# A change to a kernel

A Trainium2 kernel in Tile for eight cores. Each change is traced through the code before it is run; then its result is given, and at the end why.

## The inputs

From the reference program:

~~~python
kernel_name = 'mk_macaron_d1_jaxref_r2_fcdcc5'
_drawn_inputs = setup_float32
def setup_float32(seed: int=0):
    np.random.seed(seed)
    _w = jnp.asarray
    def _L0_attn_setup():
        import jax, jax.numpy as jnp
        import numpy as np
        import math
        B, T, D, H = (2, 1024, 512, 16)
        DH = D // H
        def _rope_tensor(t, dh):
            pos = jnp.arange(t, dtype=jnp.float32)
            angles = pos[:, None] / 10000.0 ** (jnp.arange(0, dh, 2, dtype=jnp.float32) / dh)
            rope = jnp.stack([jnp.cos(angles), jnp.sin(angles)], axis=-1).reshape(t, dh)
            return rope
        def _rotate(x):
            return jnp.stack([-x[..., 1::2], x[..., 0::2]], axis=-1).reshape(x.shape)
        key = jax.random.key(0)
        k1, k2, k3 = jax.random.split(key, 3)
        x = jax.random.normal(k1, (B, T, D), dtype=jnp.float32)
        Wqkv = jax.random.normal(k2, (3 * D, D), dtype=jnp.float32) * 0.02
        bqkv = jnp.zeros((3 * D,), dtype=jnp.float32)
        Wproj = jax.random.normal(k3, (D, D), dtype=jnp.float32) * 0.02
        bproj = jnp.zeros((D,), dtype=jnp.float32)
        return {'x': x, 'Wqkv': Wqkv, 'bqkv': bqkv, 'Wproj': Wproj, 'bproj': bproj}
    _L0_attn_in = _L0_attn_setup()
    def _L0_ffn_setup():
        import jax, jax.numpy as jnp
        import numpy as np
        D_MODEL = 512
        M = 64
        INNER = 16
        key = jax.random.key(0)
        ks = jax.random.split(key, 9)
        def init(k, shape, fan_in):
            bound = 1.0 / np.sqrt(fan_in)
            return jax.random.uniform(k, shape, jnp.float32, -bound, bound)
        x = jax.random.normal(ks[0], (16, 2048, D_MODEL), dtype=jnp.float32)
        Win = init(ks[1], (D_MODEL, M), D_MODEL)
        bin_ = init(ks[2], (M,), D_MODEL)
        W1 = init(ks[3], (M, INNER), 1)
        b1 = init(ks[4], (M, INNER), 1)
        W2 = init(ks[5], (M, INNER), INNER)
        b2 = init(ks[6], (M,), INNER)
        Wout = init(ks[7], (M, D_MODEL), M)
        bout = init(ks[8], (D_MODEL,), M)
        return {'x': x, 'Win': Win, 'bin_': bin_, 'W1': W1, 'b1': b1, 'W2': W2, 'b2': b2, 'Wout': Wout, 'bout': bout}
    _L0_ffn_in = _L0_ffn_setup()
    _d = {'L0_attn_x': _L0_attn_in['x'], 'L0_attn_Wqkv': _L0_attn_in['Wqkv'], 'L0_attn_bqkv': _L0_attn_in['bqkv'], 'L0_attn_Wproj': _L0_attn_in['Wproj'], 'L0_attn_bproj': _L0_attn_in['bproj'], 'L0_ffn_Win': _L0_ffn_in['Win'], 'L0_ffn_bin_': _L0_ffn_in['bin_'], 'L0_ffn_W1': _L0_ffn_in['W1'], 'L0_ffn_b1': _L0_ffn_in['b1'], 'L0_ffn_W2': _L0_ffn_in['W2'], 'L0_ffn_b2': _L0_ffn_in['b2'], 'L0_ffn_Wout': _L0_ffn_in['Wout'], 'L0_ffn_bout': _L0_ffn_in['bout']}
    _x0 = _d['L0_attn_x']
    _d['L0_attn_x'] = jax.random.normal(jax.random.fold_in(jax.random.key(0), 1), (4, 2048, 512), dtype=_x0.dtype)
    del _x0
    return _d
def setup_float32(seed=0):
    import zlib
    import numpy as np
    out = dict(_drawn_inputs(seed))
    spreads = {'L0_attn_bqkv': (0.0, 0.1), 'L0_attn_bproj': (0.0, 0.1)}
    factors = {'L0_ffn_bin_': 8.0}
    for name, (base, spread) in spreads.items():
        noise = np.random.default_rng([zlib.crc32(name.encode()), seed]).standard_normal(out[name].shape)
        drawn = base * np.exp(spread * noise) if base else spread * noise
        out[name] = jnp.asarray(drawn.astype(out[name].dtype))
    for name, factor in factors.items():
        out[name] = (out[name] * factor).astype(out[name].dtype)
    return out
def setup_inputs():
    return {k: jnp.asarray(v).astype(jnp.bfloat16) for k, v in setup_float32(0).items()}
~~~

## The kernel

This version passes the check below. Lines that stand in the diff are not repeated here, as marked.

~~~python
import ml_dtypes
import numpy as np
from concourse import mybir
from concourse.libnrt import (
    TRN2_NUM_CORES_PER_NODE,
    PhysicalAddress,
    get_dma_mask_from_physical,
    logical_to_physical_core_id,
)
F32 = mybir.dt.float32
BF16 = mybir.dt.bfloat16
ACT = mybir.ActivationFunctionType
OP = mybir.AluOpType
POOL = mybir.EngineType.Pool
D = 512
H = 16
DH = 32
NG = 4
NQ = 4
CW = 256
LT = 1024
VW = 33
S_BUFS = 3
W_BUFS = 1
def input_shard_spec():
    return {"L0_attn_x": (("core_a", "core_b"), None, None)}
def _tables():
    d = np.arange(DH)
    c = np.arange(LT)
    rope = np.zeros((2, 128, 2, LT), np.float32)
    mask = np.zeros((2, 128, 2, 64), np.float32)
    i = np.arange(64)
    for r in range(2):
        t = 128 * (c // 64) + 64 * r + c % 64
        ang = t[None, :] / 10000.0 ** ((d - d % 2)[:, None] / DH)
        tab = np.where((d % 2)[:, None] == 0, np.cos(ang), np.sin(ang))
        rope[r, :, 0] = np.tile(tab, (4, 1))
        rope[r, :, 1] = np.tile(1.0 - tab, (4, 1))
        own = (i[:, None] <= i[None, :]).astype(np.float32)
        other = np.full((64, 64), float(r))
        mask[r, 0:64, 0], mask[r, 64:128, 0] = other, own
        mask[r, 0:64, 1], mask[r, 64:128, 1] = own, other
    rot = np.zeros((128, 128), np.float32)
    for k in range(0, 128, 2):
        rot[k + 1, k] = -1.0
        rot[k, k + 1] = 1.0
    ones = np.zeros((128, 128), np.float32)
    ones[0] = 1.0
    const = np.stack([np.eye(128, dtype=np.float32), rot, ones], 1)
    return (x.astype(ml_dtypes.bfloat16) for x in (rope, mask, const))
def kernel(tc, ins, outs):
    nc = tc.nc
    ins = {k: v[tuple(slice(None) for _ in v.shape)] for k, v in ins.items()}
    x_in = ins["L0_attn_x"]
    out = outs[0][:, :, :]
    rope_np, mask_np, const_np = _tables()
    rope_d = nc.inline_tensor(rope_np, name="rope_tab")
    mask_d = nc.inline_tensor(mask_np, name="mask_tab")
    const_d = nc.inline_tensor(const_np, name="const_tab")
    nc.scalar.preload_act_table_set("natural_log_exp_and_others")
    from contextlib import ExitStack
    with ExitStack() as es:
        cp = es.enter_context(tc.sbuf_pool(name="cp", bufs=1))
        wp = es.enter_context(tc.sbuf_pool(name="wp", bufs=2))
        early_stack = ExitStack()
        ep = early_stack.enter_context(tc.sbuf_pool(name="ep", bufs=1))
        ps_e = early_stack.enter_context(tc.psum_pool(name="ps_e", bufs=8))
        krecv = [cp.tile([128, NG, CW], BF16, name=f"krecv{q}") for q in range(NQ)]
        vE = [cp.tile([128, 2, H * VW], BF16, name=f"vE{q}") for q in range(NQ)]
        vO = [cp.tile([128, 2, H * VW], BF16, name=f"vO{q}") for q in range(NQ)]
        recv = [
            nc.dram_tensor(f"recv{q}", [4, 512, D], BF16)[:, :, :] for q in range(NQ)
        ]
        shared = [t[:] for t in (*krecv, *vE, *vO)] + recv
        cc = es.enter_context(
            tc.collective(
                replica_groups=[list(range(8))], shared_outs=shared, sems=2 * NQ
            )
# ... lines 79 to 90 stand in the diff
        xall = cp.tile([128, NQ, 2, D], BF16, name="xall")
        xt = [xall[:, q] for q in range(NQ)]
        win = cp.tile([128, 4, 128], BF16, name="win")
        w1 = cp.tile([64, 16], BF16, name="w1")
        w2r = cp.tile([8, 128], BF16, name="w2r")
        brow = ep.tile([1, 1792], BF16, name="brow")
        exw = cp.tile([128, 8 * 128], BF16, name="exw")
        gw = cp.tile([128, 8, 128], BF16, name="gw")
        wout = cp.tile([128, D], BF16, name="wout")
        bprow = cp.tile([128, D], BF16, name="bprow")
        wq_sb = ep.tile([128, 12, D], BF16, name="wq_sb")
        wpr_sb = ep.tile([128, 4, D], BF16, name="wpr_sb")
        rope = cp.tile([128, 2, LT], BF16, name="rope")
        mask = cp.tile([128, 2, 64], BF16, name="mask")
        eps = cp.tile([128, 1], F32, name="eps")
        def load_x(lo, hi):
            for a in range(2):
                nc.sync.dma_start(
                    out=xall[64 * a : 64 * a + 64].rearrange("p q j d -> p (q j) d")[
                        :, 2 * lo : 2 * hi
                    ],
                    in_=xv[bass_ds(r, 1), a, :, 2 * lo : 2 * hi].rearrange(
# ... lines 113 to 156 stand in the diff
        nc.sync.dma_start(out=bprow[0:1, :], in_=ins["L0_attn_bproj"].unsqueeze(0))
        nc.gpsimd.affine_select(
            exw[0:64, :].rearrange("p (m i) -> p m i", i=16),
            w1[:].unsqueeze(1).broadcast_to([64, 64, 16]),
            pattern=[[-1, 64], [0, 16]],
            compare_op=OP.is_equal,
            fill=0.0,
            base=0,
            channel_multiplier=1,
        )
        nc.gpsimd.dma_start(
            out=exw[64:65, :], in_=ins["L0_ffn_b1"].flatten().unsqueeze(0)
        )
        nc.vector.tensor_scalar(wout[:], wout[:], 0.5, None, op0=OP.mult)
        w2p = ps_e.tile([128, 8], BF16, name="wk")
        nc.tensor.transpose(w2p[:], w2r[:], ident[0:8, 0:8])
        w2c = cp.tile([128, 8], BF16, name="w2c")
        nc.vector.tensor_copy(w2c[:], w2p[:])
        nc.gpsimd.affine_select(
            gw[:, :, 0:64],
            w2c[:].unsqueeze(2).broadcast_to([128, 8, 64]),
            pattern=[[128, 8], [-16, 64]],
            compare_op=OP.is_ge,
            fill=0.0,
            base=0,
            channel_multiplier=1,
        )
        nc.gpsimd.affine_select(
            gw[:, :, 0:64],
            gw[:, :, 0:64],
            pattern=[[-128, 8], [16, 64]],
            compare_op=OP.is_ge,
            fill=0.0,
            base=15,
            channel_multiplier=-1,
        )
# ... lines 193 to 207 stand in the diff
            if early[0] and flip[0] % 2:
                nc.scalar.copy(dst, src)
            else:
                nc.vector.tensor_copy(dst, src)
        pb = bank()
        for k in range(2):
            nc.tensor.matmul(
                pb[:, k : k + 1], lhsT=brow[:, 1536 + 128 * k : 1664 + 128 * k],
                rhs=onesrow[0:1, 0:1], start=True, stop=True, skip_group_check=True,
            )
        bias_f = cp.tile([128, 2], F32, name="bias_f")
        nc.vector.tensor_copy(bias_f[:], pb[:, 0:2])
        bias_s, bias_g = bias_f[:, 0:1], bias_f[:, 1:2]
        bqk = cp.tile([128, 2, NG], F32, name="bqk")
        bv = cp.tile([128, H, DH], BF16, name="bv")
        wt = cp.tile([128, 3, 4, D], BF16, name="wt")
        wpt = cp.tile([128, 4, D], BF16, name="wpt")
        def biases():
            pb = bank()
            for k in range(8):
                nc.tensor.matmul(
                    pb[:, k : k + 1], lhsT=brow[:, 128 * k : 128 * k + 128],
# ... lines 230 to 243 stand in the diff
                    p = bank(BF16)
                    for e in range(3):
                        nc.tensor.transpose(
                            p[:, 128 * e : 128 * e + 128],
# ... lines 248 to 260 stand in the diff
                for k in range(4):
                    nc.tensor.transpose(
                        p[:, 128 * k : 128 * k + 128],
                        wpr_sb[:, k, 128 * kd : 128 * kd + 128],
# ... lines 265 to 302 stand in the diff
                    p[:, 0:CW], lhsT=win[:, kd, :], rhs=xT[:, kd, :],
# ... lines 304 to 351 stand in the diff
        vown = [cp.tile([128, 2, H, VW], BF16, name=f"vown{q}") for q in range(NQ)]
        kall = [cp.tile([128, NG, 4, 128], BF16, name=f"kall{q}") for q in range(NQ)]
        for q in range(NQ):
# ... lines 355 to 419 stand in the diff
            kdst = krecv[q][:].rearrange("p g c -> p (g c)")
            vsrc = vown[q][:].rearrange("p j h e -> p (j h e)")
            for arm in tc.SwitchCoreId([POOL], n=NODE):
                peer = int(arm) ^ 1
                pa = PhysicalAddress.from_phys(peer)
                m = get_dma_mask_from_physical(int(arm), peer)
                for dst, src in (
                    (kdst, ksrc),
                    (vE[q][64:128].rearrange("p j e -> p (j e)"), vsrc[0:64]),
                    (vO[q][0:64].rearrange("p j e -> p (j e)"), vsrc[64:128]),
                ):
                    cc.remote_dma(
                        dst, src, remote_sem=cc.sems[q], pid=pa.pnc, routing_id=pa.rid,
                        dma_engine_mask=m,
                    )
            nc.sync.dma_start(
                out=vE[q][0:64].rearrange("p j e -> p (j e)"), in_=vsrc[0:64]
            )
            nc.sync.dma_start(
                out=vO[q][64:128].rearrange("p j e -> p (j e)"), in_=vsrc[64:128]
            )
        def kcopy(q, own):
            for a in range(2):
                dst = kall[q][:].rearrange("p g (j a) s -> p g j a s", a=2)[:, :, :, a]
                src = kT[q] if own else krecv[q]
                src = src[:].rearrange("p g (j a i) -> p g j a i", j=2, a=2)[:, :, :, a]
                lo = 64 * (a if own else 1 - a)
                nc.vector.tensor_copy(dst[:, :, :, lo : lo + 64], src)
        def arrive(q):
            cc.wait_inc(
                cc.sems[q], 48, acquire=[krecv[q][:], vE[q][:], vO[q][:]]
            )
            kcopy(q, False)
        SC = DH ** -0.5
        pidx = [0]
        def units(q):
            res = []
            for i in range(2 * q):
                res.append([(2 * i, 0, 256, 0), (2 * i + 1, 0, 256, 256)])
            m = 4 * q
            res.append([(m + 1, 64, 192, 0), (m, 0, 256, 192)])
            res.append([(m + 3, 192, 64, 0), (m + 2, 128, 128, 64)])
            return res
        ysb = {}
        rden = {}
# ... lines 465 to 471 stand in the diff
            tiles = [late["s"].tile([128, 2, 512], F32, name="sc") for _ in range(2)]
            for m, c0, w, off in u:
                for h in range(4):
                    nc.tensor.matmul(
                        tiles[h // 2][:, h % 2, off : off + w],
                        lhsT=kall[m // 4][32 * h : 32 * h + 32, g, m % 4, :],
# ... lines 478 to 483 stand in the diff
                    tiles[pr][:, :, 0:width], ACT.Exp, scale=SC,
                )
            if u[0][0] >= 4 * q:
                b = u[1][3]
                dia = pt[:, :, 64 : 64 + 2 * b].rearrange("p h (b c) -> p h b c", b=2)
                dia = dia[:, :, :, 0:64]
                nc.gpsimd.tensor_tensor(
                    dia, dia, mask[:].unsqueeze(1).broadcast_to([128, 4, 2, 64]),
                    op=OP.mult,
                )
            return pt
        accs = {}
        def values(q, g, ui, us, pt):
            u = us[ui]
            if ui == 0:
                accs[0] = late["a"].tile([128, 2, 4, VW], F32, name="acc")
                accs[1] = set()
            acc, first = accs[0], accs[1]
            n_last = {}
            for vi, v in enumerate(us):
                for si, (m, c0, w, off) in enumerate(v):
                    for tt in range(2):
                        if c0 < 128 * tt + 128:
                            n_last[tt] = (vi, si)
            for si, (m, c0, w, off) in enumerate(u):
                for tt in range(2):
                    lo = 128 * tt - c0
                    if lo + 128 <= 0:
                        continue
                    for h in range(4):
                        if lo >= 0:
                            st = pt[:, h, 64 + off + lo : 64 + off + lo + 128]
                        else:
                            st = pt[:, h, 0:128]
                        nc.tensor.matmul(
                            acc[:, tt, h, :], lhsT=st, rhs=vblock(m, 4 * g + h),
                            start=tt not in first, stop=n_last[tt] == (ui, si),
                            skip_group_check=True,
                        )
                    first.add(tt)
            if ui == len(us) - 1:
                rd = rden[q][:, g]
                nc.vector.reciprocal(rd, acc[:, :, :, 32:33])
                nc.vector.tensor_tensor(
                    ysb[q][:].rearrange("p t (h d) -> p t h d", h=H)[
                        :, :, 4 * g : 4 * g + 4, :
                    ],
# ... lines 531 to 570 stand in the diff
        ov = out.rearrange("b (q j a w i) d -> b w q a i j d", q=NQ, j=2, a=2, w=2, i=64)
        def gather(q, o):
            sem = cc.sems[NQ + q]
            for arm in tc.SwitchCoreId([POOL], n=4 * NODE):
                me = int(arm) % NODE
                first = arm.logical - arm.logical % 8
                rank = arm.logical % 8
                peer = logical_to_physical_core_id(first, arm.node_id_4, trn_type="TRN2") % NODE
                if rank:
                    pa = PhysicalAddress.from_phys(peer)
                    dst = recv[q][rank // 2].rearrange(
                        "(j a w i) d -> w a i j d", j=2, a=2, w=2
                    )[rank % 2]
                    for a in range(2):
                        cc.remote_dma(
                            dst[a], o[64 * a : 64 * a + 64], remote_sem=sem, pid=pa.pnc,
                            routing_id=pa.rid, dma_engine_mask=masks8(me, peer),
                        )
                else:
                    cc.wait_inc(sem, 7 * 16, acquire=[recv[q]])
            with tc.If(pid == 0):
                part = recv[q][0].rearrange("(j a w i) d -> w a i j d", j=2, a=2, w=2)[1]
                for a in range(2):
                    pa_ = slice(64 * a, 64 * a + 64)
                    nc.sync.dma_start(out=ov[0, 0, q, a], in_=o[pa_])
                nc.sync.dma_start(
                    out=out[1:4, 512 * q : 512 * q + 512, :], in_=recv[q][1:4]
                )
                for a in range(2):
                    nc.sync.dma_start(out=ov[0, 1, q, a], in_=part[a])
        def masks8(a, b):
            m, n = get_dma_mask_from_physical(a, b), 0
            for e in range(16):
                if m >> e & 1:
                    n += 1
                    if n > 8:
                        m &= ~(1 << e)
            return m
        for q in range(NQ):
            ysb[q] = cp.tile([128, 2, D], BF16, name=f"ysb{q}")
            rden[q] = cp.tile([128, NG, 2, 4, 1], F32, name=f"rden{q}")
        x1T = {}
# ... lines 613 to 621 stand in the diff
            kcopy(q, True)
# ... lines 623 to 629 stand in the diff
        def prework(q):
            yield from prework_a(q)
            yield from prework_k(q)
            yield from prework_q(q)
        def chain(*gens):
            for gen in gens:
                yield from gen
        def together(*gens):
            gens = list(gens)
            while gens:
                for gen in list(gens):
                    try:
# ... lines 642 to 666 stand in the diff
            nc.gpsimd.memset(t[:, :, 0:64], 0.0)
        steps = []
        for q in range(NQ):
            us = units(q)
# ... lines 671 to 709 stand in the diff
~~~

## The check

Each version is built for the chip and then run in the instruction-level simulator with its race detector on. The run must end, and the outputs must be finite and agree with the reference within bounds. A version can fail by a data race, a semaphore race, a deadlock, NaN or inf, wrong values, a read of memory that it has not written, or a refusal by the build. The simulator fills memory that was never written with NaN and refuses most reads of bytes that still belong to an earlier tile. Tile gives a tile its slot at its first write; tiles of one tag take their slots in the order in which the code first writes them, while other ready work may be reordered; a deadlock over slots is found when the kernel is built.

## Change 1, to the kernel above

~~~diff
--- before.py
+++ after.py
@@ -79,12 +79,6 @@
         )
         pid = nc.sync.partition_id()
         r = pid % 2
-        ENG = mybir.EngineType
-        es.enter_context(
-            tc.manual_schedule(
-                engines={ENG.PE, ENG.Activation, ENG.DVE, ENG.Pool, ENG.SP}
-            )
-        )
         const = cp.tile([128, 3, 128], BF16, name="const")
         ident, rotp, onesrow = const[:, 0, :], const[:, 1, :], const[:, 2, :]
         xv = x_in[0].rearrange("(n a w i) d -> w a i n d", n=2 * NQ, a=2, w=2, i=64)
@@ -113,44 +107,44 @@
                         "w i n d -> (w i) n d"
                     ),
                 )
+        nc.vector.memset(wout[:], 0.0)
         nc.vector.memset(brow[:, 1536:1792], 0.0)
         nc.vector.memset(brow[:, 1600:1601], 1.0)
         nc.vector.memset(brow[:, 1728:1729], 1.0)
-        nc.vector.memset(wout[:], 0.0)
         nc.vector.memset(exw[:], 0.0)
         nc.vector.memset(gw[:], 0.0)
         nc.vector.memset(win[:, :, 64:128], 0.0)
         nc.vector.memset(eps[:], 1e-5)
         nc.vector.memset(bprow[:], 0.0)
+        load_x(0, 1)
         nc.scalar.dma_start(out=const[:], in_=const_d[:, :, :])
         nc.scalar.dma_start(
             out=win[:, :, 0:64],
             in_=ins["L0_ffn_Win"].rearrange("(k p) m -> p k m", p=128),
         )
-        load_x(0, 1)
         nc.gpsimd.dma_start(out=w1[:], in_=ins["L0_ffn_W1"])
         nc.gpsimd.dma_start(
             out=w2r[:], in_=ins["L0_ffn_W2"].flatten().rearrange("(k p) -> k p", p=128)
         )
         nc.gpsimd.dma_start(out=brow[:, 1536:1600], in_=ins["L0_ffn_bin_"].unsqueeze(0))
         nc.gpsimd.dma_start(out=brow[:, 1664:1728], in_=ins["L0_ffn_b2"].unsqueeze(0))
-        nc.gpsimd.dma_start(out=wout[0:64, :], in_=ins["L0_ffn_Wout"])
-        nc.gpsimd.dma_start(out=wout[64:65, :], in_=ins["L0_ffn_bout"].unsqueeze(0))
+        nc.scalar.dma_start(out=wout[0:64, :], in_=ins["L0_ffn_Wout"])
+        nc.scalar.dma_start(out=wout[64:65, :], in_=ins["L0_ffn_bout"].unsqueeze(0))
         wqv = ins["L0_attn_Wqkv"].rearrange("(k p) d -> p k d", p=128)
+        load_x(1, 2)
         nc.sync.dma_start(out=wq_sb[:, 0:6], in_=wqv[:, 0:6])
-        load_x(1, 2)
+        nc.sync.dma_start(
+            out=brow[:, 0:1536].rearrange("o (c n d) -> o c n d", c=3, d=DH),
+            in_=ins["L0_attn_bqkv"].rearrange("(n c d) -> c n d", c=3, d=DH).unsqueeze(0),
+        )
         nc.sync.dma_start(out=wq_sb[:, 6:12], in_=wqv[:, 6:12])
         nc.sync.dma_start(
             out=rope[:], in_=rope_d[bass_ds(r, 1)].rearrange("w p k c -> (w p) k c")
         )
         nc.sync.dma_start(
-            out=brow[:, 0:1536].rearrange("o (c n d) -> o c n d", c=3, d=DH),
-            in_=ins["L0_attn_bqkv"].rearrange("(n c d) -> c n d", c=3, d=DH).unsqueeze(0),
+            out=mask[:], in_=mask_d[bass_ds(r, 1)].rearrange("w p k c -> (w p) k c")
         )
         load_x(2, NQ)
-        nc.sync.dma_start(
-            out=mask[:], in_=mask_d[bass_ds(r, 1)].rearrange("w p k c -> (w p) k c")
-        )
         nc.sync.dma_start(
             out=wpr_sb[:], in_=ins["L0_attn_Wproj"].rearrange("(k p) d -> p k d", p=128)
         )
@@ -193,15 +187,11 @@
         early = [True]
         flip = [0]
         late = {}
-        def width():
-            return 512 if early[0] else 256
         def bank(dt=F32):
+            n = 512 if dt == F32 else 1024
             if early[0]:
-                n = 512 if dt == F32 else 1024
                 return ps_e.tile([128, n], dt, name="wk")[:]
-            flip[0] += 1
-            p = late["w"][:, 256 * (flip[0] % 2) : 256 * (flip[0] % 2) + 256]
-            return p if dt == F32 else p.bitcast(dt)
+            return late["p"].tile([128, n], dt, name="wk")[:]
         def evac(dst, src):
             if early[0]:
                 flip[0] += 1
@@ -230,14 +220,14 @@
                     rhs=onesrow[0:1, 0:1], start=True, stop=True, skip_group_check=True,
                 )
             nc.vector.tensor_copy(bqk[:].rearrange("p c g -> p (c g)"), pb[:, 0:8])
-            yield
+            yield True
             pb = bank()
             nc.tensor.matmul(
                 pb[:, 0:512], lhsT=onesrow[0:1, :], rhs=brow[:, 1024:1536],
                 start=True, stop=True,
             )
             nc.scalar.copy(bv[:].rearrange("p h d -> p (h d)"), pb[:, 0:512])
-            yield
+            yield True
         def transpose_weights():
             for g in range(NG):
                 for kd in range(4):
@@ -248,13 +238,13 @@
                             wq_sb[:, 3 * g + e, 128 * kd : 128 * kd + 128],
                             ident,
                         )
-                    evac(
+                    nc.scalar.copy(
                         wt[:, :, kd, 128 * g : 128 * g + 128].rearrange(
                             "p c (h d) -> p h c d", h=4
                         ),
                         p[:, 0:384].rearrange("p (h c d) -> p h c d", h=4, c=3),
                     )
-                    yield
+                    yield True
         def transpose_wproj():
             for kd in range(4):
                 p = bank(BF16)
@@ -265,38 +255,68 @@
                         ident,
                     )
                 evac(wpt[:, kd, :], p[:, 0:512])
-                yield
-        def layernorm_t(src, xT):
+                yield True
+        def stats(src):
             st = wp.tile([128, 2, 6], F32, name="st")
             mv = wp.tile([128, 2, 2], F32, name="mv")
             rs = wp.tile([128, 2], F32, name="rs")
-            for j in range(2):
+            def tile(j):
                 nc.vector.bn_stats(st[:, j], src[:, j])
                 nc.vector.bn_aggr(mv[:, j], st[:, j])
-                yield
+            return tile, mv, rs
+        def layernorm_t(src, xT, sts=None):
+            if sts is None:
+                sts = stats(src)
+                sts[0](0)
+                sts[0](1)
+            _, mv, rs = sts
+            yield False
             nc.scalar.activation(rs[:], mv[:, :, 1], ACT.Ln, bias=eps[:])
             nc.scalar.activation(rs[:], rs[:], ACT.Exp, scale=-0.5)
+            yield False
             xh = wp.tile([128, 2, D], BF16, name="xh")
             for j in range(2):
-                nc.vector.tensor_scalar(
-                    xh[:, j], src[:, j], mv[:, j, 0:1], rs[:, j : j + 1],
-                    op0=OP.subtract, op1=OP.mult,
-                )
-            yield
+                if early[0] and j:
+                    nb = wp.tile([128, 1], F32, name="nb")
+                    nc.vector.scalar_tensor_tensor(
+                        nb[:], mv[:, j, 0:1], -1.0, rs[:, j : j + 1],
+                        op0=OP.mult, op1=OP.mult,
+                    )
+                    nc.scalar.activation(
+                        xh[:, j], src[:, j], ACT.Identity, bias=nb[:],
+                        scale=rs[:, j : j + 1],
+                    )
+                else:
+                    nc.vector.tensor_scalar(
+                        xh[:, j], src[:, j], mv[:, j, 0:1], rs[:, j : j + 1],
+                        op0=OP.subtract, op1=OP.mult,
+                    )
+            yield False
+            yield from transposed(xh, xT)
+        def transposed(xh, xT):
+            p = None
             for j in range(2):
-                p = bank(BF16)
+                if early[0] or j == 0:
+                    p = bank(BF16)
+                o = 0 if early[0] else 512 * j
                 for kd in range(4):
                     nc.tensor.transpose(
-                        p[:, 128 * kd : 128 * kd + 128],
+                        p[:, o + 128 * kd : o + 128 * kd + 128],
                         xh[:, j, 128 * kd : 128 * kd + 128],
                         ident,
                     )
-                evac(
-                    xT[:, :, 128 * j : 128 * j + 128],
-                    p[:, 0:512].rearrange("p (k c) -> p k c", k=4),
-                )
-                yield
-        def ffn(xT, res, dst):
+                if early[0]:
+                    evac(
+                        xT[:, :, 128 * j : 128 * j + 128],
+                        p[:, 0:512].rearrange("p (k c) -> p k c", k=4),
+                    )
+            if not early[0]:
+                nc.vector.tensor_copy(
+                    xT[:].rearrange("p k (j c) -> p j k c", j=2),
+                    p.rearrange("p (j k c) -> p j k c", j=2, k=4),
+                )
+            yield True
+        def ffn(xT, res, dst, sts=None):
             p = bank()
             for kd in range(4):
                 nc.tensor.matmul(
@@ -304,48 +324,55 @@
                     start=kd == 0, stop=kd == 3,
                 )
             sT = wp.tile([128, CW], BF16, name="sT")
-            nc.vector.tensor_scalar(sT[:], p[:, 0:CW], bias_s, None, op0=OP.add)
-            yield
+            add_bias(sT[:], p[:, 0:CW], bias_s)
+            yield True
             hT = wp.tile([128, 8, CW], BF16, name="hT")
-            n = width() // CW
-            for k in range(0, 8, n):
+            for k in range(0, 8, 2):
                 p = bank()
-                for e in range(n):
+                for e in range(2):
                     nc.tensor.matmul(
                         p[:, CW * e : CW * e + CW],
                         lhsT=exw[:, 128 * (k + e) : 128 * (k + e) + 128],
                         rhs=sT[:], start=True, stop=True,
                     )
-                dsth = hT[:, k : k + n, :]
-                srch = p[:, 0 : n * CW].rearrange("p (e c) -> p e c", e=n)
+                dsth = hT[:, k : k + 2, :]
+                srch = p[:, 0:512].rearrange("p (e c) -> p e c", e=2)
                 if early[0] and k % 4:
                     nc.scalar.activation(dsth, srch, ACT.Relu)
                 else:
                     nc.vector.tensor_scalar(dsth, srch, 0.0, None, op0=OP.max)
-                yield
+                yield True
             p = bank()
             for k in range(8):
                 nc.tensor.matmul(
                     p[:, 0:CW], lhsT=gw[:, k, :], rhs=hT[:, k, :],
                     start=k == 0, stop=k == 7,
                 )
-                if k == 3 and not early[0]:
-                    yield
             gT = wp.tile([128, CW], BF16, name="gT")
-            nc.vector.tensor_scalar(gT[:], p[:, 0:CW], bias_g, None, op0=OP.add)
-            yield
-            n = width()
+            add_bias(gT[:], p[:, 0:CW], bias_g)
+            yield True
             for j in range(2):
-                for c in range(0, D, n):
-                    p = bank()
+                p = bank()
+                fold = early[0] and j == 1
+                nc.tensor.matmul(
+                    p[:, 0:D], lhsT=gT[:, 128 * j : 128 * j + 128], rhs=wout[:],
+                    start=True, stop=not fold,
+                )
+                if fold:
                     nc.tensor.matmul(
-                        p[:, 0:n], lhsT=gT[:, 128 * j : 128 * j + 128],
-                        rhs=wout[:, c : c + n], start=True, stop=True,
-                    )
-                    nc.vector.tensor_tensor(
-                        dst[:, j, c : c + n], p[:, 0:n], res[:, j, c : c + n], op=OP.add
-                    )
-                    yield
+                        p[:, 0:D], lhsT=ident, rhs=res[:, j], start=False, stop=True
+                    )
+                    nc.scalar.copy(dst[:, j], p[:, 0:D])
+                else:
+                    nc.vector.tensor_tensor(dst[:, j], p[:, 0:D], res[:, j], op=OP.add)
+                if sts is not None:
+                    sts[0](j)
+                yield True
+        def add_bias(dst, src, bias):
+            if early[0]:
+                nc.scalar.activation(dst, src, ACT.Identity, bias=bias)
+            else:
+                nc.vector.tensor_scalar(dst, src, bias, None, op0=OP.add)
         x1 = [cp.tile([128, 2, D], F32, name=f"x1_{q}") for q in range(NQ)]
         qT = [cp.tile([128, NG, CW], BF16, name=f"qT{q}") for q in range(NQ)]
         kT = [cp.tile([128, NG, CW], BF16, name=f"kT{q}") for q in range(NQ)]
@@ -355,65 +382,58 @@
             nc.gpsimd.memset(vown[q][:, :, :, 32:33], 1.0)
         def qk(q, xT, c, dstT):
             cs = slice(CW * q, CW * q + CW)
-            n = width() // CW
-            for g0 in range(0, NG, n):
+            for g0 in range(0, NG, 2):
                 raw = wp.tile([128, 2, CW], BF16, name="raw")
                 p = bank()
-                for e in range(n):
+                for e in range(2):
                     g = g0 + e
-                    pe = p[:, CW * e : CW * e + CW]
                     for kd in range(4):
                         nc.tensor.matmul(
-                            pe, lhsT=wt[:, c, kd, 128 * g : 128 * g + 128],
+                            p[:, CW * e : CW * e + CW],
+                            lhsT=wt[:, c, kd, 128 * g : 128 * g + 128],
                             rhs=xT[:, kd, :], start=kd == 0, stop=kd == 3,
                         )
-                    if early[0]:
-                        nc.scalar.activation(
-                            raw[:, e], pe, ACT.Identity, bias=bqk[:, c, g : g + 1]
-                        )
-                    else:
-                        nc.vector.tensor_scalar(
-                            raw[:, e], pe, bqk[:, c, g : g + 1], None, op0=OP.add
-                        )
-                yield
+                for e in range(2):
+                    add_bias(
+                        raw[:, e], p[:, CW * e : CW * e + CW],
+                        bqk[:, c, g0 + e : g0 + e + 1],
+                    )
+                yield True
                 t1 = wp.tile([128, 2, CW], BF16, name="t1")
                 nc.gpsimd.tensor_tensor(
-                    t1[:, 0:n], raw[:, 0:n],
-                    rope[:, 0, cs].unsqueeze(1).broadcast_to([128, n, CW]),
+                    t1[:], raw[:],
+                    rope[:, 0, cs].unsqueeze(1).broadcast_to([128, 2, CW]),
                     op=OP.mult,
                 )
                 pr = bank()
                 nc.tensor.matmul(
-                    pr[:, 0 : n * CW], lhsT=rotp,
-                    rhs=raw[:, 0:n].rearrange("p e c -> p (e c)"), start=True, stop=True,
+                    pr[:, 0:512], lhsT=rotp,
+                    rhs=raw[:].rearrange("p e c -> p (e c)"), start=True, stop=True,
                 )
                 t2 = wp.tile([128, 2, CW], BF16, name="t2")
                 nc.vector.tensor_tensor(
-                    t2[:, 0:n], pr[:, 0 : n * CW].rearrange("p (e c) -> p e c", e=n),
-                    rope[:, 1, cs].unsqueeze(1).broadcast_to([128, n, CW]),
+                    t2[:], pr[:, 0:512].rearrange("p (e c) -> p e c", e=2),
+                    rope[:, 1, cs].unsqueeze(1).broadcast_to([128, 2, CW]),
                     op=OP.mult,
                 )
-                yield
+                yield True
                 nc.vector.tensor_tensor(
-                    dstT[:, g0 : g0 + n, :], t1[:, 0:n], t2[:, 0:n], op=OP.add
+                    dstT[:, g0 : g0 + 2, :], t1[:], t2[:], op=OP.add
                 )
         def vproj(q, xT):
-            n = width()
             for j in range(2):
-                for c in range(0, D, n):
-                    p = bank()
-                    for kd in range(4):
-                        nc.tensor.matmul(
-                            p[:, 0:n], lhsT=xT[:, kd, 128 * j : 128 * j + 128],
-                            rhs=wt[:, 2, kd, c : c + n], start=kd == 0, stop=kd == 3,
-                        )
-                    h0, h1 = c // DH, (c + n) // DH
-                    nc.vector.tensor_tensor(
-                        vown[q][:, j, h0:h1, 0:32],
-                        p[:, 0:n].rearrange("p (h d) -> p h d", d=DH),
-                        bv[:, h0:h1], op=OP.add,
-                    )
-                    yield
+                p = bank()
+                for kd in range(4):
+                    nc.tensor.matmul(
+                        p[:, 0:D], lhsT=xT[:, kd, 128 * j : 128 * j + 128],
+                        rhs=wt[:, 2, kd, :], start=kd == 0, stop=kd == 3,
+                    )
+                nc.vector.tensor_tensor(
+                    vown[q][:, j, :, 0:32],
+                    p[:, 0:D].rearrange("p (h d) -> p h d", d=DH),
+                    bv[:], op=OP.add,
+                )
+                yield True
         NODE = TRN2_NUM_CORES_PER_NODE
         def send(q):
             ksrc = kT[q][:].rearrange("p g c -> p (g c)")
@@ -465,7 +485,7 @@
         def vblock(m, h):
             t = vE if m % 2 == 0 else vO
             return t[m // 4][:, (m % 4) // 2, VW * h : VW * h + VW]
-        def scores(q, g, u):
+        def scores(q, g, u, piece):
             width = sum(s[2] for s in u)
             pt = ptile[pidx[0] % NP]
             pidx[0] += 1
@@ -478,6 +498,7 @@
                         rhs=qT[q][32 * h : 32 * h + 32, g, c0 : c0 + w],
                         start=True, stop=True,
                     )
+            piece()
             for pr in range(2):
                 nc.scalar.activation(
                     pt[:, 2 * pr : 2 * pr + 2, 64 : 64 + width],
@@ -531,40 +552,25 @@
                     acc[:, :, :, 0:32], rd.broadcast_to([128, 2, 4, 32]), op=OP.mult,
                 )
         def post(q):
-            y = ysb[q]
             yT = wp.tile([128, 4, CW], BF16, name="yT")
+            yield from transposed(ysb[q], yT)
+            x2 = wp.tile([128, 2, D], F32, name="x2")
+            sts = stats(x2)
             for j in range(2):
-                p = bank(BF16)
+                p = bank()
                 for kd in range(4):
-                    nc.tensor.transpose(
-                        p[:, 128 * kd : 128 * kd + 128],
-                        y[:, j, 128 * kd : 128 * kd + 128], ident,
-                    )
-                nc.vector.tensor_copy(
-                    yT[:, :, 128 * j : 128 * j + 128],
-                    p[:, 0:512].rearrange("p (k c) -> p k c", k=4),
-                )
-                yield
-            x2 = wp.tile([128, 2, D], F32, name="x2")
-            n = width()
-            for j in range(2):
-                for c in range(0, D, n):
-                    p = bank()
-                    for kd in range(4):
-                        nc.tensor.matmul(
-                            p[:, 0:n], lhsT=yT[:, kd, 128 * j : 128 * j + 128],
-                            rhs=wpt[:, kd, c : c + n], start=kd == 0, stop=False,
-                        )
                     nc.tensor.matmul(
-                        p[:, 0:n], lhsT=onesrow, rhs=bprow[:, c : c + n],
-                        start=False, stop=True,
-                    )
-                    nc.vector.tensor_tensor(
-                        x2[:, j, c : c + n], p[:, 0:n], x1[q][:, j, c : c + n], op=OP.add
-                    )
-                    yield
+                        p[:, 0:D], lhsT=yT[:, kd, 128 * j : 128 * j + 128],
+                        rhs=wpt[:, kd, :], start=kd == 0, stop=False,
+                    )
+                nc.tensor.matmul(
+                    p[:, 0:D], lhsT=onesrow, rhs=bprow[:], start=False, stop=True
+                )
+                nc.vector.tensor_tensor(x2[:, j], p[:, 0:D], x1[q][:, j], op=OP.add)
+                sts[0](j)
+                yield True
             xT = wp.tile([128, 4, CW], BF16, name="xT")
-            yield from layernorm_t(x2, xT)
+            yield from layernorm_t(x2, xT, sts)
             o = wp.tile([128, 2, D], BF16, name="o")
             yield from ffn(xT, x2, o)
             gather(q, o)
@@ -613,9 +619,10 @@
         def prework_a(q):
             xT = wp.tile([128, 4, CW], BF16, name="xT")
             yield from layernorm_t(xt[q], xT)
-            yield from ffn(xT, xt[q], x1[q])
+            sts = stats(x1[q])
+            yield from ffn(xT, xt[q], x1[q], sts)
             x1T[q] = wp.tile([128, 4, CW], BF16, name="x1T")
-            yield from layernorm_t(x1[q], x1T[q])
+            yield from layernorm_t(x1[q], x1T[q], sts)
         def prework_k(q):
             yield from qk(q, x1T[q], 1, kT[q])
             yield from vproj(q, x1T[q])
@@ -623,7 +630,8 @@
             send(q)
         def prework_q(q):
             yield from qk(q, x1T[q], 0, qT[q])
-            arrive(q)
+            if q:
+                arrive(q)
         def drain(gen):
             for _ in gen:
                 pass
@@ -642,25 +650,23 @@
                         next(gen)
                     except StopIteration:
                         gens.remove(gen)
-        c1 = prework_a(1)
-        wts = transpose_weights()
-        c0 = prework_a(0)
-        for k, _ in enumerate(c0):
-            next(wts, None)
-            if k >= 6:
-                next(c1, None)
-        drain(wts)
+        drain(prework_a(0))
+        drain(transpose_weights())
         drain(biases())
-        together(prework_k(0), c1)
-        together(prework_k(1), prework_q(0), transpose_wproj())
-        drain(prework_q(1))
+        drain(qk(0, x1T[0], 1, kT[0]))
+        drain(vproj(0, x1T[0]))
+        kcopy(0, True)
+        drain(prework_a(1))
+        send(0)
+        drain(prework_k(1))
+        drain(qk(0, x1T[0], 0, qT[0]))
+        drain(transpose_wproj())
         early[0] = False
         early_stack.close()
         lp = es.enter_context(tc.sbuf_pool(name="lp", bufs=1))
         late["s"] = es.enter_context(tc.psum_pool(name="ps_s", bufs=S_BUFS))
         late["a"] = es.enter_context(tc.psum_pool(name="ps_a", bufs=1))
         late["p"] = es.enter_context(tc.psum_pool(name="ps_w", bufs=W_BUFS))
-        late["w"] = late["p"].tile([128, 512], F32, name="wk")
         NP = 5
         ptile = [lp.tile([128, 4, 576], BF16, name=f"pt{k}") for k in range(NP)]
         for t in ptile:
@@ -671,39 +677,42 @@
             for g in range(NG):
                 for ui in range(len(us)):
                     steps.append((q, g, ui, us))
+        pre = {q: prework(q) for q in range(2, NQ)}
+        pre[1] = prework_q(1)
         jobs = {
-            0: [prework(2)],
-            1: [],
-            2: [prework(3), post(0)],
+            0: [pre[1], pre[2]],
+            1: [pre[3]],
+            2: [post(0)],
             3: [post(1), post(2)],
         }
-        need = {2: [], 3: []}
         queue = []
         def slot():
+            for gen in list(queue):
+                r = next(gen, None)
+                if r is None:
+                    queue.remove(gen)
+                elif r:
+                    return
+        ENG = mybir.EngineType
+        order = {ENG.PE, ENG.Activation, ENG.DVE, ENG.Pool}
+        LAG = 2
+        with tc.manual_schedule(engines=order):
+            pts = []
+            arrive(0)
+            for n, (q, g, ui, us) in enumerate(steps):
+                if g == 0 and ui == 0:
+                    while q and pre[q] in queue:
+                        slot()
+                if g == (1 if q < 2 else 0) and ui == len(us) - 1 or n == 0:
+                    queue.extend(jobs.pop(q, []))
+                pts.append(scores(q, g, us[ui], slot))
+                if n >= LAG:
+                    values(*steps[n - LAG], pts[n - LAG])
+            for n in range(len(steps) - LAG, len(steps)):
+                values(*steps[n], pts[n])
             while queue:
-                try:
-                    next(queue[0])
-                    return
-                except StopIteration:
-                    queue.pop(0)
-        LAG = 2
-        pts = []
-        for n, (q, g, ui, us) in enumerate(steps):
-            if g == 0 and ui == 0:
-                while queue and q >= 2:
-                    slot()
-            if g == 0 and ui == min(3, len(us) - 1):
-                queue.extend(jobs[q])
-            pts.append(scores(q, g, us[ui]))
-            slot()
-            if n >= LAG:
-                values(*steps[n - LAG], pts[n - LAG])
-            slot()
-        for n in range(len(steps) - LAG, len(steps)):
-            values(*steps[n], pts[n])
-        while queue:
-            slot()
-        drain(post(NQ - 1))
+                slot()
+            drain(post(NQ - 1))
 def bass_ds(start, size):
     import concourse.bass as bass
     return bass.ds(start, size)
~~~

### Trace

1. The diff, hunk by hunk.
 - The kernel-wide `tc.manual_schedule` over five engines goes.
 - Loads: `memset(wout)` first; `load_x`, `wout`, `brow` and `mask` loads change queue or place.
 - `bank()`: late banks are tiles of tag `wk` in `late["p"]` (W_BUFS = 1), not halves of one tile; `width` goes.
 - Yields become `True`/`False`; `stats` is split from `layernorm_t`; a new tag `nb`; `transposed` uses one 1024-wide bf16 bank late.
 - `ffn`: `add_bias`, 512-wide banks, residual folded into PE when early and `j == 1`.
 - `qk`, `vproj`, `post`: 512-wide banks.
 - `scores` calls `piece()` before its Exp.
 - `arrive(0)` and `prework_q(1)` move late; job lists, `slot` and a manual schedule without SP cover the steps loop and the work after it.

2. Loads. Does a DMA into `wout` run before its memset, or the 0.5 scaling before the DMA? Order of writes in the code is memset, two DMAs on `nc.scalar`, then `nc.vector.tensor_scalar(wout[:], wout[:], 0.5, ...)`. All name one tile, and the framework orders overlapping accesses. Rows 65 to 127 stay zero. `brow[:, 0:1536]` is filled before `biases()`, and `wq_sb` halves before `transpose_weights`. Every byte has a writer.

3. PSUM space. Early: `ps_e` has 8 one-bank slots. Late: `sc` is 2*512*4 = 4096 B, 2 banks, times 3 = 6; `acc` is 264*4 = 1056 B, 1 bank; `wk` is 512 F32 or 1024 BF16 = 2048 B, 1 bank. Total 8 of 8, exact. The old `late["w"]` tile is gone, so it takes no second slot.

4. With one `wk` slot and PE in program order, is any bank still unread when another generator takes the next? Each bank's reader must precede the yield. `ffn`: `add_bias(sT...)`, then `yield True`; the `hT` copies likewise; the output's `tensor_tensor` precedes its yield. `qk`: both `add_bias` calls, yield; `pr` is read by `t2`, yield. `vproj`, `post` and `transposed` have their reads before `yield True`. The `yield False` points in `layernorm_t` hold no bank. No bank lives across a yield, so its release always lies earlier in program order.

5. SBUF tags of two slots in the manual section. `slot` runs the first generator; only on `False` does the next get a turn.
 - n = 0: queue [pre1, pre2]. pre1 is `qk` alone, all `True`, so pre2 stands still until pre1 ends. Live `x1T`: 1 and then 2.
 - q = 1: pre1 has already ended, at n = 4, so `while q and pre[q] in queue: slot()` has nothing to do at its start. pre3 enters at g = 1, so `x1T[3]` is first written after the last read of `x1T[1]`; `x1T[2]` holds the other slot.
 - q = 2 start finishes pre2; post(0) enters beside pre3 only, so `xT`, `mv`, `rs`, `xh` have at most two holders.
 - q = 3: possibly post0, post1, post2. The dangerous tag is `x2`, read until the end of `ffn`. post0 yields `False` three times, but before post1 and post2 enter at ui = 7, so neither gets a turn from those. post0 then yields `True` until it ends. Only afterwards does post1 yield `False` and post2 start, so post2's `x2` takes post0's slot with the readers behind it.
 - `drain(post(NQ - 1))` begins after the queue is empty.
 The third holder never appears.

6. `piece()` between score matmuls and Exp. Step n writes two `sc` tiles out of three slots; the second slot's previous reader is the Exp of step n-1, earlier on Activation. The piece needs neither this step's Exp nor its `pt`. `values` runs two steps later against five `ptile`s. Does any piece depend on something later in the code? `post(2)` needs `ysb[2]`: it enters at q = 3, ui = 7, whereas the last q = 2 values are issued at q = 3, ui = 1. That settles it.

7. Step keys. `steps` at n = 0 pops jobs[0]; g = 1 of q = 0 pops an empty list. q = 1 pops [pre3] at g = 1, ui = 3. q = 2 and 3 pop at g = 0, ui = 5 and 7. Every job is started; `pre[0]` is never looked up because of `while q and`.

8. Removed waits and arrivals. `arrive` was inside `prework_q(0)`; now `arrive(0)` opens the manual block ahead of `scores(0)`. For q = 1, `if q: arrive(q)` ends pre1, drained before the q = 1 scores; q = 2 and 3 likewise. Each semaphore `cc.sems[q]` still sees three transfers of 16, equal to 48, and one wait. Could the cores wait in a ring? All run one program; `send(q)` stands before `arrive(q)`, and the earlier waits on the sender, arrive(q-1) and so on, rest on still earlier sends. `gather` makes only rank 0 wait, on sends at the same program point. No ring arises.

9. Sends under automatic scheduling. `send(0)` reads `kT[0]`, completed by the `dstT` add at the end of the drained `qk`, and `vown[0]` with its ones column. SP's local copies into `vE[q][0:64]` are disjoint in partitions from the remote ones, and `acquire=[krecv, vE, vO]` names the whole tiles. SP outside the manual set: its DMAs are ordered by tracked tiles. How the builder treats SP's `tc.If` inside such a block is not shown.

10. New operands. `nb` is mv * -1 * rs, so the activation gives rs*x - mean*rs, equal to the VectorE form. `fold`: `res` is `xt[q]`, BF16, in both early uses; post's F32 `x2` runs with `early` false, so no mixed-dtype matmul. The accumulation has `start=True, stop=False`, then `start=False`, same columns, nothing between in that bank. The Trainium skill's PSUM page says such a second matmul adds where the bit is set; here it is set. The evacuation is one `nc.scalar.copy`.

11. Late `transposed`. Eight 128-column BF16 transposes fill 1024 elements, even unit-stride runs; the copy maps (j k c) to `xT` as p j k c, shapes [128, 2, 4, 128] both sides. `yT` later reads `yT[:, kd, 128*j:...]`, consistent.

12. Statistics. `sts[0](j)` follows the write of `dst[:, j]` or `x2[:, j]`; both halves exist before `mv[:, :, 1]` is read. `layernorm_t` with `sts` given does not recompute. Every `mv` byte read is written.

13. Early order. `biases()` and the weight transposes finish before any `qk`; `bias_f` exists before `prework_a(0)`. `x1T[0]` and `x1T[1]` are both live until `qk(0, x1T[0], 0, qT[0])`: two slots, two tiles. `transpose_wproj` precedes `early_stack.close()`, so `ptile` memsets reuse bytes whose readers are known.

14. Weighing. No printed line produces an unordered access, an unwritten read, or a slot cycle. The riskiest new access is the single `wk` bank shared by interleaved generators; the evacuation before each `yield True` closes it, and the three-way `x2` case is closed by the priority in `slot`. What remains open is the mixture of automatic and manual scheduling with SP left out. The forecast is a pass.

Verdict before the run: it passes the check (chance of passing: 77 in 100).

### Result

The version passed the check.

## Why change 1 passed

A near version deadlocked:

~~~text
concourse.bass_interp.DeadlockException: Deadlock detected!
Tile sc_1475 (needed by I-1478, InstMatmult from kernel.py::495) is waiting for a slot of tag 'sc' (without tag= or offset=, a tile's tag is its name) of pool 'ps_s' (bufs=3); all of that tag's slots are held by sc_1449, sc_1450, sc_1474.
If the tiles on a line above must be live at the same time, raise bufs= for their tag or give some of them another tag.
Core 0, ins I-1421, BassTilePoolBoundary (release boundary of pool ep) from kernel.py::664 deadlocked waiting for instruction I-1583, InstMatmult from kernel.py::252 to complete in instruction I-1421
[cut]
~~~

From that version to this one:

~~~diff
--- before.py
+++ after.py
@@ -661,4 +661,5 @@
         drain(prework_k(1))
         drain(qk(0, x1T[0], 0, qT[0]))
+        drain(transpose_wproj())
         early[0] = False
         early_stack.close()
@@ -680,5 +681,5 @@
         pre[1] = prework_q(1)
         jobs = {
-            0: [pre[1], transpose_wproj(), pre[2]],
+            0: [pre[1], pre[2]],
             1: [pre[3]],
             2: [post(0)],
~~~

The easiest place to break is the early pool's release. `wpr_sb` lives in `ep`, and `transpose_wproj` is its only printed reader on PE. This version issues `drain(transpose_wproj())` before `early_stack.close()`, so the transposes precede the score matmuls and the release waits on no later work. The kernel before the change had the same protection: `together(prework_k(1), prework_q(0), transpose_wproj())` stood before the close.

The near version instead held `transpose_wproj()` in `jobs[0]`, so its transposes became pieces that run inside `scores`, after a step's score matmuls. Its message shows `I-1421`, the release boundary of pool `ep`, waiting for `I-1583`, a matmul that by line count is the transpose of `wpr_sb`. `I-1478`, a score matmul, needs an `sc` slot for a fourth tile while `sc_1449`, `sc_1450` and `sc_1474` hold all three slots.

The link between the two is likely, not printed: the `Exp` that would free the first slot writes a `ptile` of `lp`, which waits for `ep`'s space. `I-1583` stands behind `I-1478` in the manually ordered PE stream, which closes the cycle. More `sc` slots, as the message suggests, are not run.

The deciding rule, from code and message, is that a pool's release waits for every reader of its tiles.

On a chip. No chip run of this version is shown, and a pass in the simulator leaves that open.

The trace in hindsight. The forecast was right. Step 13 decided it: "`transpose_wproj` precedes `early_stack.close()`" is the exact difference from the deadlocked version, though step 14 ranked the single `wk` bank as the riskiest access instead. Step 6's slot account also holds: three `sc` slots and two tiles per step make the fourth tile wait for a slot; the message shows that wait, and the code gives step 0's `Exp` as the reader that frees the slot.

No step's conclusion proves false. Step 5's "only on `False` does the next get a turn" is too narrow: `slot` also moves on when a generator ends (`r is None`), which adds no holder, because the ended generator has issued its last read.

Step 9's open doubt, SP left out of the manual schedule and its `tc.If` inside the block, is settled for the builder and simulator only. Step 8's send order can be read in full: `prework_k` ends with `kcopy(q, True)` and `send(q)`.

To carry over. When work is moved into a later, manually ordered section, check that no moved instruction reads a tile of a pool closed before that section. Otherwise the pool's release can wait on work queued behind instructions that need the released space.
